# A change to a kernel

A Trainium2 kernel in raw Bass. Each change is traced through the code before it is run; then its result is given, and at the end why.

## The inputs

From the reference program:

~~~python
kernel_name = 'mk_seq_postln_d1_jaxref_r8_b9e803'
~~~

The reference program's inputs, by name, type and shape:

~~~text
L0_attn_input_embeds: bfloat16 [4, 1024, 128]
L0_attn_Wq: bfloat16 [1024, 128]
L0_attn_bq: bfloat16 [1024]
L0_attn_Wk: bfloat16 [1024, 128]
L0_attn_bk: bfloat16 [1024]
L0_attn_Wv: bfloat16 [1024, 128]
L0_attn_bv: bfloat16 [1024]
L0_attn_Wo: bfloat16 [128, 1024]
L0_attn_bo: bfloat16 [128]
L0_ffn_w12: float32 [8, 256, 128]
L0_ffn_w3: float32 [8, 128, 128]
L0_ffn_shared_w1: float32 [512, 128]
L0_ffn_shared_w2: float32 [512, 128]
L0_ffn_shared_w3: float32 [128, 512]
L0_ffn_router_w: float32 [8, 128]
L0_ffn_expert_bias: float32 [8]
~~~

## The kernel

This version passes the check below. Parts that the changes do not touch are left out, as marked.

~~~python
from contextlib import ExitStack
import numpy as np
import concourse.bass as bass
from concourse import mybir
F32 = mybir.dt.float32
F32R = mybir.dt.float32r
BF16 = mybir.dt.bfloat16
ALU = mybir.AluOpType
ACT = mybir.ActivationFunctionType
AX = mybir.AxisListType
P = 128
NB, S, D = 4, 1024, 128
NH, DH = 16, 64
PAIRS = NH // 2
NT = NB * S // P
KT = S // P
NE, FH = 8, 128
NSH = 4
NBLK = NE + NSH
GT = 4
NG = NT // GT
EPS = 1e-5
# ... lines 23 to 32 stand in the diff
    ctx = ExitStack()
    with ctx:
        def sb(name, shape, dt):
# ... lines 36 to 54 stand in the diff
        bkf = sb("bkf", [P, PAIRS], F32)
# ... lines 56 to 62 stand in the diff
        rw_rest = sb("rw_rest", [P, 2, NE], F32)
        ebias = sb("ebias", [P, NE], F32)
        earlier = sb("earlier", [P, NE, NE], F32)
        cos = sb("cos", [P, S], BF16)
        sin = sb("sin", [P, S], BF16)
# ... lines 68 to 75 stand in the diff
        qk_swap = sb("qk_swap", [P, 2, S], BF16)
# ... lines 77 to 87 stand in the diff
        raw_w = sum1[:, 0:2 * NBLK, :]
        attn_tr = qk_raw
# ... lines 90 to 99 left out
        sig, sel, rank, gate = (
            qk_rope[:].rearrange("p a s -> p (a s)").bitcast(F32)[:, NT * NE * k:NT * NE * (k + 1)]
            .rearrange("p (t e) -> p t e", t=NT) for k in range(4))
        above = aug_f[:, 0:NT * NE * NE].rearrange("p (t e f) -> p t e f", t=NT, e=NE)
        equal = aug_g[:, 0:NT * NE * NE].rearrange("p (t e f) -> p t e f", t=NT, e=NE)
# ... lines 105 to 122 stand in the diff
        misc_full = sem("misc_full")
        misc_done = sem("misc_done")
        st_full = sem("st_full")
        exp_done = sem("exp_done")
        pv_done = sem("pv_done")
        rec_done = sem("rec_done")
        norm_done = sem("norm_done")
        hi_done = sem("hi_done")
        hl_done = sem("hl_done")
# ... lines 132 to 137 stand in the diff
        rope0 = sem("rope0")
        w_split = sem("w_split")
# ... lines 140 to 143 left out
        y_full = sem("y_full")
        sum1_done = sem("sum1_done")
# ... lines 146 to 163 left out
        out_ready = sem("out_ready")
        stored = sem("stored")
# ... lines 166 to 186 stand in the diff
                        sp.dma_start(qk_swap[32 * r:32 * r + 32, qk, :],
                                     qk_raw[32 * s:32 * s + 32, qk, :]).then_inc(swap_in, 16)
            def spread(par):
# ... lines 190 to 403 stand in the diff
                                   start=True, stop=True, skip_group_check=True)
# ... lines 405 to 415 stand in the diff
                    T = i * 2 + u
                    if not (last and u == 1):
                        if not (first and u == 0):
# ... lines 419 to 421 left out
                    if not first:
                        pe.wait_ge(sum1_done, T - 1)
# ... lines 424 to 429 left out
            pe.wait_ge(sum1_done, NT)
            def x1_group(G):
                for u in range(GT):
                    if u == 0:
                        pe.wait_ge(x1_done, G * GT + GT)
# ... lines 435 to 437 left out
                    mm = pe.matmul(ring[:, 0, u * P:u * P + P], x1[:, G * GT + u, :], ident[:],
                                   start=True, stop=True, skip_group_check=True)
                mm.then_inc(x1t_full, 1)
# ... lines 441 to 447 stand in the diff
            x1_group(0)
# ... lines 449 to 458 stand in the diff
                for k in range(2):
                    if not (first and c < 2):
                        pe.wait_ge((silu_done, hid_done)[k], i - 1)
                    b = 2 * c + k
                    for part in range(2):
                        mm = pe.matmul(H[c % 2][k], (w_hi, w_lo)[part][:, b, :], x1T[:, bass.ts(G, 512)],
                                       start=(part == 0), stop=(part == 1))
                mm.then_inc(h_full, 1)
            def ffn_down(G, c, gp, first):
                u, part = c // 3, c % 3
                if not (first and u == 0):
                    pe.wait_ge(ac, (G * GT + u - 1) * CHAIN + (4, 8, 9)[part])
                for b in range(4):
                    blk = part * 4 + b
                    o = Y[part][:, b * D:b * D + D] if part < 2 else Y[2][:, 0:D]
                    mm = pe.matmul(o, hid[:, gp, blk, u * P:u * P + P], w3[:, blk, :],
                                   start=(part < 2 or b == 0), stop=(part < 2 or b == 3),
                                   skip_group_check=True)
                mm.then_inc(yp_full, 1)
            def ffn_group(G, gp, first=False, second=False):
                for c in range(NBLK):
                    ffn_up(G, c, first)
                    if not first:
                        if c == 0:
                            pe.wait_ge(hid_done, G * NBLK)
# ... lines 484 to 489 left out
            pe.wait_ge(hid_done, NG * NBLK)
            for c in range(NBLK):
# ... lines 492 to 501 stand in the diff
            dve.wait_ge(ld_qk, 80)
# ... lines 503 to 516 stand in the diff
                dve.tensor_reduce(nmax[:, hp, q:q + 1], ring[:, r, :], AX.X, ALU.max,
                                  negate=True).then_inc(max_done, 1)
            def split_max(hp, head):
                dve.wait_ge(max_done, head * 8 + 8)
                dve.tensor_copy(nmax_hl[:, hp, 0:KT], nmax[:, hp, :]).then_inc(hi_done, 1)
# ... lines 522 to 567 stand in the diff
            dve.wait_ge(r_split, 2)
            dve.tensor_copy(rw[:, 1, :], rw_rest[:, 0, :]).then_inc(r_split, 1)
# ... lines 570 to 573 left out
            dve.wait_ge(w_split, 2)
            def b1(i, first):
# ... lines 576 to 582 stand in the diff
                    dve.wait_ge(stat_done, T + 1)
                    dve.memset(spacer[:], 0.0)
# ... lines 585 to 591 left out
            dve.reciprocal(rstd[:], std[:]).then_inc(ln, 1)
            dve.wait_ge(ln, 1)
            dve.wait_ge(mvc_done, NT)
            dve.scalar_tensor_tensor(shift[:], mv1[:, :, 0], -1.0, rstd[:], ALU.mult, ALU.mult).then_inc(ln, 1)
            dve.wait_ge(ln, 2)
            dve.wait_ge(sum1_done, NT)
            def x1_group(G):
                for u in range(GT):
                    T = G * GT + u
                    dve.tensor_scalar(x1[:, T, :], sum1[:, T, :], rstd[:, bass.ds(T, 1)],
                                      shift[:, bass.ds(T, 1)], ALU.mult, ALU.add).then_inc(x1_done, 1)
# ... lines 603 to 611 left out
            dve.tensor_scalar(rank, sig, 1.0, None, ALU.add).then_inc(rt, 1)
            dve.wait_ge(rt, 1)
            dve.reciprocal(sig, rank).then_inc(rt, 1)
            dve.wait_ge(rt, 2)
            dve.tensor_tensor(sel, sig, ebias[:].unsqueeze(1).to_broadcast([P, NT, NE]),
                              ALU.add).then_inc(rt, 1)
# ... lines 618 to 626 left out
            dve.tensor_tensor(above, above, equal, ALU.add).then_inc(rt, 1)
            dve.wait_ge(rt, 7)
            dve.tensor_reduce(rank, above, AX.X, ALU.add).then_inc(rt, 1)
# ... lines 630 to 636 stand in the diff
                dve.wait_ge(h_full, i + 1)
                dve.wait_ge(silu_done, i + 1)
                dve.tensor_tensor(hid[:, gp, c, :], silu[:, c % 2, :], H2[c % 2], ALU.mult).then_inc(hid_done, 1)
            def down(G, c):
                u, part = c // 3, c % 3
                T = G * GT + u
                dve.wait_ge(yp_full, T * 3 + part + 1)
                n = T * CHAIN + 4 * part
                if part < 2:
                    for b in range(4):
# ... lines 647 to 650 left out
                        ins = dve.scalar_tensor_tensor(acc[:, e % 2, :], Y[part][:, b * D:b * D + D],
                                                       gate[:, T, e:e + 1], src, ALU.mult, ALU.add)
                        ins.then_inc(ac, 1)
# ... lines 654 to 677 left out
            dve.reciprocal(rstd[:], std[:]).then_inc(ln2, 1)
# ... lines 679 to 681 left out
            for T in range(NT):
                ins = dve.tensor_scalar(sum2[:, T, :], sum2[:, T, :], rstd[:, T:T + 1], shift[:, T:T + 1],
                                        ALU.mult, ALU.add)
                if T % GT == GT - 1:
# ... lines 686 to 744 stand in the diff
            body(BODIES - 1, True)
            act.wait_ge(cos_done, 2 * (NB * PAIRS - 1))
            act.wait_ge(swap_in, 128 * NB * PAIRS)
            def b1(i, first):
                for u in range(2):
                    T = i * 2 + u
                    act.wait_ge(tr_full, T + 1)
                    if not first:
                        act.wait_ge(y_full, T - 1)
                    act.activation(attn_tr[:, u, :], ring[:, u, :], ACT.Copy).then_inc(tr_done, 1)
# ... lines 755 to 757 left out
            act.wait_ge(mvc_done, NT)
            act.activation(std[:], mv1[:, :, 1], ACT.Sqrt, bias=eps[:]).then_inc(std_done, 1)
            def x1_group(G):
                act.wait_ge(x1t_full, G + 1)
                act.activation(x1T[:, bass.ts(G, 512)], ring[:, 0, 0:512], ACT.Copy).then_inc(x1t_r, 1)
# ... lines 763 to 769 stand in the diff
                for c in range(NBLK):
                    i = G * NBLK + c
                    act.wait_ge(h_full, i + 1)
                    if not (first and c < 2):
# ... lines 774 to 780 left out
            act.wait_ge(ac, NT * CHAIN)
            act.activation(std[:], mv2[:, :, 1], ACT.Sqrt, bias=eps[:]).then_inc(std_done, 1)
# ... lines 783 to 789 stand in the diff
                    pool.tensor_tensor(qk_swap[:, k, :], qk_swap[:, k, :], sin[:], ALU.mult).then_inc(sin_done, 1)
                if first:
                    pool.wait_ge(aug_in, 96)
                else:
                    pool.wait_ge(aug_in, n * 96)
                for k in range(2):
                    pool.wait_ge(cos_done, (n - 1) * 2 + 1 + k)
                    pool.wait_ge(sin_done, (n - 1) * 2 + 1 + k)
# ... lines 798 to 808 stand in the diff
            pool.tensor_copy(w_hi[:], raw_w).then_inc(w_split, 1)
# ... lines 810 to 857 left out
~~~

## The check

Each version is built for the chip and then run in the instruction-level simulator with its race detector on. The run must end, and the outputs must be finite and agree with the reference within bounds. A version can fail by a data race, a semaphore race, a deadlock, NaN or inf, wrong values, a read of memory that it has not written, or a refusal by the build. The simulator fills memory that was never written with NaN and refuses most reads of bytes that still belong to an earlier tile. The race detector takes semaphore waits and drains, with what follows from them, as order. Queue order serves between TensorE's matmuls and transposes, except in the row-tile case below; on another engine it does not order a compute instruction's write after an earlier compute instruction's read, whatever the distance. It also counts as data races, when nothing orders them, two engines on one PSUM bank and 32-partition quadrant, reads included; two matmuls from different row tiles of one tiling mode into one bank and quadrant; and two Pool instructions in which different Q7 cores both read or both write the same 16 partitions, the cores being counted from each operand's start partition. A wait on an engine's compute instruction covers its earlier compute instructions. Most reads of SBUF or PSUM bytes last written under another tensor's name are refused, padding included.

## Change 1, to the kernel above

~~~diff
--- before.py
+++ after.py
@@ -23,10 +23,22 @@
 SCALE = DH ** -0.5
 BODIES = NB * PAIRS // 2
 LEAD = 12
-PBUF = 4
-PRO_EVACS = 6
+PBUF = 8
+HALF = 512
+PRO_EVACS = 11
 CHAIN = NE + 4
-BODY_EVACS = 10
+BODY_EVACS = 16
+PV_AT = {4: (0, 1), 5: (2, 3), 6: (4,), 7: (5,)}
+PV_LATE = {0: (6,), 1: (7,)}
+def odd_products(t, last):
+    at = {}
+    if t % 2 == 0 and not last:
+        at.update({0: ("q", 0), 2: ("q", 1), 4: ("k", 0), 6: ("k", 1)})
+    if not (last and t == 3):
+        at[10] = ("m", 0)
+    if t % 2 == 0 and not (last and t == 2):
+        at.update({12: ("v", 0), 14: ("v", 1)})
+    return at
 def is_static(x):
     return isinstance(x, int)
 def build(nc, a, out):
@@ -36,19 +48,18 @@
             return ctx.enter_context(nc.sbuf_tensor(name, shape, dt))
         def sem(name):
             return ctx.enter_context(nc.semaphore(name))
-        arena = sb("arena", [P, NT * NH * DH], BF16)
-        attn = arena[:].rearrange("p (b q c) -> p b q c", b=NB, q=KT)
-        attn_t = arena[:].rearrange("p (t c) -> p t c", t=NT)
-        arena_f = arena[:].bitcast(F32)
+        ARENA = NT * NH * DH
+        arena = sb("arena", [P, ARENA + NH * DH], BF16)
+        attn_t = arena[:, 0:ARENA].rearrange("p (t c) -> p t c", t=NT)
+        arena_f = arena[:, 0:ARENA].bitcast(F32)
         hid = arena_f[:, 0:2 * NBLK * 512].rearrange("p (g c t) -> p g c t", g=2, c=NBLK)
         sum2 = arena_f[:, 2 * NBLK * 512:].rearrange("p (t d) -> p t d", t=NT)
         raw_rw = sb("raw_rw", [P, NE], F32)
         xT = sb("xT", [P, NB * S], BF16)
         x1 = xT[:].rearrange("p (t d) -> p t d", t=NT)
         xtok = sb("xtok", [P, NT, D], BF16)
-        wq = sb("wq", [P, NH * DH], BF16)
-        wk = sb("wk", [P, NH * DH], BF16)
-        wv = sb("wv", [P, NH * DH], BF16)
+        wqkv = sb("wqkv", [P, 3, NH * DH], BF16)
+        wq, wk, wv = (wqkv[:, k, :] for k in range(3))
         bq = sb("bq", [P, PAIRS], BF16)
         bk = sb("bk", [P, PAIRS], BF16)
         bqf = sb("bqf", [P, PAIRS], F32)
@@ -56,7 +67,7 @@
         bv = sb("bv", [1, NH * DH], BF16)
         bo = sb("bo", [1, D], BF16)
         wo = sb("wo", [P, PAIRS, D], BF16)
-        w3 = sb("w3", [P, NBLK, D], F32)
+        w3 = wqkv[:].rearrange("p a n -> p (a n)").bitcast(F32).rearrange("p (b d) -> p b d", b=NBLK)
         w_hi = sb("w_hi", [P, 2 * NBLK, FH], F32R)
         w_lo = sb("w_lo", [P, 2 * NBLK, FH], F32R)
         rw = sb("rw", [P, 3, NE], BF16)
@@ -68,8 +79,6 @@
         ident = sb("ident", [P, P], BF16)
         ones = sb("ones", [1, P], BF16)
         eps = sb("eps", [P, 1], F32)
-        zeros = sb("zeros", [2, S], BF16)
-        onesr = sb("onesr", [2, S], BF16)
         q_aug = sb("q_aug", [P, 2, 2, S], BF16)
         k_aug = sb("k_aug", [P, 2, 2, S], BF16)
         qk_raw = sb("qk_raw", [P, 2, S], BF16)
@@ -77,11 +86,11 @@
         qk_cos = sb("qk_cos", [P, 2, S], BF16)
         qk_rope = sb("qk_rope", [P, 2, S], BF16)
         vt = sb("vt", [P, 2, KT, 2, DH + 1], BF16)
-        prob = sb("prob", [P, PBUF, S], BF16)
+        prob = sb("prob", [P, PBUF, HALF], BF16)
         nmax = sb("nmax", [P, 2, KT], F32)
         nmax_hl = sb("nmax_hl", [P, 2, 2 * KT], BF16)
         nmax_t = sb("nmax_t", [2 * KT, P], BF16)
-        recip = sb("recip", [P, 2, KT], F32)
+        recip = sb("recip", [P, KT // 2], F32)
         aug_f = q_aug[:].rearrange("p a b s -> p (a b s)").bitcast(F32)
         aug_g = k_aug[:].rearrange("p a b s -> p (a b s)").bitcast(F32)
         sum1 = sb("sum1", [P, NT, D], F32)
@@ -105,18 +114,21 @@
         silu = prob[:].rearrange("p a s -> p (a s)").bitcast(F32)[:, 0:1024].rearrange("p (a s) -> p a s", a=2)
         acc = sb("acc", [P, 2, D], F32)
         pS = ctx.enter_context(nc.psum_tensor("pS", [P, 2, 512], F32))
-        pO = ctx.enter_context(nc.psum_tensor("pO", [P, 2, 512], F32))
+        pY = ctx.enter_context(nc.psum_tensor("pY", [P, 2, 512], F32))
         ring = ctx.enter_context(nc.psum_tensor("ring", [P, 2, 1024], F32))
-        o_view = pO[:, :, 0:4 * (DH + 1)].rearrange("p a (q c) -> p a q c", q=4)
+        odd = pY[:, 1, :]
+        o_view = pY[:, 0, 0:4 * (DH + 1)].rearrange("p (q c) -> p q c", q=4)
+        odd_m = pY[0:2 * KT, 1, 0:P // 2].bitcast(BF16)
         ld_qk = sem("ld_qk")
         ld_v = sem("ld_v")
         ld_rope = sem("ld_rope")
         ld_w = sem("ld_w")
         ld_b = sem("ld_b")
+        ld_w3 = sem("ld_w3")
         ld_id = sem("ld_id")
         aug_zero = sem("aug_zero")
+        memz = sem("memz")
         consts = sem("consts")
-        aug_ones = sem("aug_ones")
         bias_f = sem("bias_f")
         score_full = sem("score_full")
         max_done = sem("max_done")
@@ -132,6 +144,7 @@
         mrow_in = sem("mrow_in")
         swap_in = sem("swap_in")
         aug_in = sem("aug_in")
+        bias_done = sem("bias_done")
         cos_done = sem("cos_done")
         sin_done = sem("sin_done")
         rope_done = sem("rope_done")
@@ -166,21 +179,17 @@
         block = ctx.enter_context(nc.Block())
         ROWS = [slice(0, DH), slice(DH, P)]
         MROW = [DH, 0]
+        ZROW = DH + 2
         @block.sync
         def _(sp):
-            sp.dma_start(wq[:], a["wqT"]).then_inc(ld_qk, 16)
+            sp.dma_start(wq, a["wqT"]).then_inc(ld_qk, 16)
             sp.dma_start(xT[:, 0:S], a["xT"][:, 0:S]).then_inc(ld_qk, 16)
             sp.dma_start(bq[:], a["bqT"]).then_inc(ld_qk, 16)
             sp.dma_start(bk[:], a["bkT"]).then_inc(ld_qk, 16)
-            sp.dma_start(wk[:], a["wkT"]).then_inc(ld_qk, 16)
+            sp.dma_start(wk, a["wkT"]).then_inc(ld_qk, 16)
             sp.dma_start(cos[:], a["cos"]).then_inc(ld_rope, 16)
             sp.dma_start(sin[:], a["sin"]).then_inc(ld_rope, 16)
-            sp.wait_ge(consts, 1)
-            sp.wait_ge(aug_zero, 1)
-            for par in range(2):
-                for h in range(2):
-                    sp.dma_start(k_aug[MROW[h]:MROW[h] + 2, par, h, :], onesr[:]).then_inc(aug_ones, 16)
-            def swap(n):
+            def swap():
                 for qk in range(2):
                     for r in range(4):
                         s = r ^ 1
@@ -190,214 +199,171 @@
                 for h in range(2):
                     sp.dma_start(q_aug[ROWS[h], par, h, :], qk_rope[ROWS[h], 0, :]).then_inc(aug_in, 16)
                     sp.dma_start(k_aug[ROWS[h], par, h, :], qk_rope[ROWS[h], 1, :]).then_inc(aug_in, 16)
-                    sp.dma_start(q_aug[MROW[h]:MROW[h] + 2, par, h, :], zeros[:]).then_inc(aug_in, 16)
+                    sp.dma_start(q_aug[MROW[h]:MROW[h] + 2, par, h, :],
+                                 k_aug[ZROW:ZROW + 2, par, 0, :]).then_inc(aug_in, 16)
             def maxima(par, h):
                 for part in range(2):
                     sp.dma_start(q_aug[MROW[h] + part:MROW[h] + part + 1, par, h, :],
                                  nmax_t[KT * part:KT * part + KT, :]).then_inc(mrow_in, 16)
-            sp.wait_ge(misc_done, 2)
-            swap(0)
-            sp.dma_start(wv[:], a["wvT"]).then_inc(ld_v, 16)
+            sp.wait_ge(rope0, 2)
+            swap()
+            sp.dma_start(wv, a["wvT"]).then_inc(ld_v, 16)
             sp.dma_start(bv[:], a["bv"]).then_inc(ld_v, 16)
             sp.dma_start(ident[:], a["ident"]).then_inc(ld_id, 16)
+            sp.wait_ge(aug_zero, 1)
+            sp.wait_ge(rope0, 8)
+            spread(0)
             sp.dma_start(xT[:, S:], a["xT"][:, S:]).then_inc(ld_qk, 16)
-            sp.wait_ge(rope0, 6)
-            spread(0)
-            sp.wait_ge(misc_done, 5)
-            swap(1)
-            sp.wait_ge(misc_done, 6)
+            sp.wait_ge(bias_done, 2)
+            swap()
+            sp.wait_ge(misc_done, PRO_EVACS)
             maxima(0, 0)
             sp.dma_start(xtok[:], a["xtok"]).then_inc(ld_b, 16)
             sp.dma_start(bo[:], a["bo"]).then_inc(ld_b, 16)
             sp.dma_start(wo[:], a["woT"]).then_inc(ld_b, 16)
             sp.dma_start(raw_w, a["w_upT"]).then_inc(ld_w, 16)
-            sp.dma_start(w3[:], a["w_downT"]).then_inc(ld_b, 16)
             sp.dma_start(raw_rw[:], a["rwT"]).then_inc(ld_b, 16)
             sp.dma_start(ebias[:], a["ebias"]).then_inc(ld_b, 16)
             sp.dma_start(earlier[:], a["earlier"]).then_inc(ld_b, 16)
             def body(j, last=False):
+                evacs = j * BODY_EVACS + PRO_EVACS
                 for t in range(4):
                     g = j * 4 + t
-                    e0 = j * BODY_EVACS + PRO_EVACS + 5 * (t // 2)
-                    if t % 2 == 0:
-                        n = j * 2 + t // 2
-                        par = (t // 2 + 1) % 2
-                        if not (last and t == 2):
-                            if t or not is_static(j) or j:
-                                sp.wait_ge(st_full, g * 16)
-                            sp.wait_ge(rope_done, n * 2 + 2)
-                            spread(par)
-                        if not last:
-                            sp.wait_ge(misc_done, e0 + 2)
-                            swap(0)
-                        evac = e0 + (0 if last else 2)
-                        if last:
-                            evac = j * BODY_EVACS + PRO_EVACS + (0 if t == 0 else 3)
-                    else:
-                        evac = e0 + 4
-                        if last:
-                            evac = j * BODY_EVACS + PRO_EVACS + 2
-                    if last and t == 3:
-                        continue
-                    sp.wait_ge(misc_done, evac + 1)
-                    maxima(((t + 1) % 4) // 2, (t + 1) % 2)
+                    n = j * 2 + t // 2
+                    order = sorted(odd_products(t, last).items())
+                    if t % 2 == 0 and not (last and t == 2):
+                        if not (is_static(j) and j == 0 and t == 0):
+                            sp.wait_ge(st_full, g * 16)
+                        sp.wait_ge(rope_done, n * 2 + 2)
+                        spread((t // 2 + 1) % 2)
+                    if t % 2 == 0 and not last:
+                        sp.wait_ge(bias_done, n * 2 + 4)
+                        swap()
+                    for i, (_, (kind, _)) in enumerate(order):
+                        if kind == "m":
+                            sp.wait_ge(misc_done, evacs + i + 1)
+                            maxima(((t + 1) % 4) // 2, (t + 1) % 2)
+                    evacs = evacs + len(order)
             body(0)
             with sp.Fori(1, BODIES - 1) as j:
                 body(j)
             body(BODIES - 1, True)
+            sp.wait_ge(misc_done, (BODIES - 1) * BODY_EVACS + PRO_EVACS + 5)
+            sp.dma_start(w3, a["w_downT"]).then_inc(ld_w3, 16)
             for g in range(NG):
                 sp.wait_ge(out_ready, g + 1)
                 sp.dma_start(out[:, g * GT:(g + 1) * GT, :], sum2[:, g * GT:(g + 1) * GT, :]).then_inc(stored, 16)
             sp.wait_ge(stored, 16 * NG)
-        def extras(t, last):
-            e = []
-            if t % 2 == 0 and not last:
-                e += [(0, "q"), (1, "k")]
-            if not (last and t == 3):
-                e += [(4, "m")]
-            if t % 2 == 0 and not (last and t == 2):
-                e += [(6, "v")]
-            return e
-        def jobs(last):
-            js = []
-            for t in range(4):
-                for kt in range(KT):
-                    if not (last and 8 * t + kt + LEAD >= 32):
-                        js.append((t, kt, "max"))
-                    js += [(t, kt, kind) for at, kind in extras(t, last) if at == kt]
-            return js
-        def job_after(j, js, i):
-            kinds = [k == "max" for _, _, k in js]
-            if i < 0:
-                return max_done, j * 32 + LEAD + 1 + i
-            if kinds[i]:
-                return max_done, j * 32 + LEAD + sum(kinds[:i + 1])
-            return misc_done, j * BODY_EVACS + PRO_EVACS + (i + 1 - sum(kinds[:i + 1]))
         @block.tensor
         def _(pe):
-            def score_mm(r, par, h, q):
-                for half in range(2):
-                    mm = pe.matmul(ring[:, r, half * 512:half * 512 + 512],
-                                   q_aug[:, par, h, q * P:q * P + P],
-                                   k_aug[:, par, h, half * 512:half * 512 + 512], start=True, stop=True)
-                mm.then_inc(score_full, 1)
-            def proj_mm(r, w, n_b, n_p):
-                for half in range(2):
-                    mm = pe.matmul(ring[:, r, half * 512:half * 512 + 512], w[:, bass.ts(n_p, P)],
-                                   xT[:, bass.ds(n_b * S + half * 512, 512)], start=True, stop=True)
-                mm.then_inc(misc_full, 1)
-            def v_mm(r, n_b, n_p):
-                for kt in range(KT):
-                    o = ring[:, r, kt * P:kt * P + P]
-                    pe.matmul(o, xT[:, bass.ds(n_b * S + kt * P, P)], wv[:, bass.ts(n_p, P)],
+            def score_mm(r, par, h, q, half):
+                mm = pe.matmul(ring[:, r, half * 512:half * 512 + 512], q_aug[:, par, h, q * P:q * P + P],
+                               k_aug[:, par, h, half * 512:half * 512 + 512], start=True, stop=True)
+                if half:
+                    mm.then_inc(score_full, 1)
+            def qk_mm(kind, half, n_b, n_p):
+                w = wq if kind == "q" else wk
+                pe.matmul(odd, w[:, bass.ts(n_p, P)], xT[:, bass.ds(n_b * S + half * 512, 512)],
+                          start=True, stop=True).then_inc(misc_full, 1)
+            def v_mm(half, n_b, n_p):
+                for k in range(4):
+                    o = pY[:, 1, k * P:k * P + P]
+                    pe.matmul(o, xT[:, bass.ds(n_b * S + half * 512 + k * P, P)], wv[:, bass.ts(n_p, P)],
                               start=True, stop=False, skip_group_check=True)
                     mm = pe.matmul(o, ones[:], bv[:, bass.ts(n_p, P)], start=False, stop=True,
                                    skip_group_check=True)
                 mm.then_inc(misc_full, 1)
-            def max_tr(r, head_par):
-                pe.transpose(ring[0:2 * KT, r, 0:P // 2].bitcast(BF16), nmax_hl[:, head_par, :],
-                             ident[:]).then_inc(misc_full, 1)
-            def pv_mm(par, h, kt, first_write):
-                for q in range(KT):
-                    mm = pe.matmul(o_view[:, q // 4, q % 4, :], prob[:, kt % PBUF, q * P:q * P + P],
-                                   vt[:, par, kt, h, :], start=(kt == 0 and q % 4 == 0),
-                                   stop=(kt == KT - 1), skip_group_check=True)
+            def max_tr(head_par):
+                pe.transpose(odd_m, nmax_hl[:, head_par, :], ident[:]).then_inc(misc_full, 1)
+            def pv_mm(par, h, qh, kt):
+                for q in range(4):
+                    mm = pe.matmul(o_view[:, q, :], prob[:, kt, q * P:q * P + P], vt[:, par, kt, h, :],
+                                   start=(kt == 0 and q == 0), stop=(kt == KT - 1), skip_group_check=True)
                 mm.then_inc(pv_done, 1)
             pe.wait_ge(ld_qk, 80)
-            proj_mm(0, wq, 0, 0)
-            proj_mm(1, wk, 0, 0)
+            qk_mm("q", 0, 0, 0)
+            for i, (kind, half) in enumerate((("q", 1), ("k", 0), ("k", 1))):
+                pe.wait_ge(misc_done, i + 1)
+                qk_mm(kind, half, 0, 0)
             pe.wait_ge(ld_v, 32)
             pe.wait_ge(consts, 1)
-            pe.wait_ge(misc_done, 1)
-            v_mm(0, 0, 0)
-            pe.wait_ge(misc_done, 2)
-            proj_mm(1, wq, 0, 1)
-            pe.wait_ge(misc_done, 3)
-            proj_mm(0, wk, 0, 1)
+            for half in range(2):
+                pe.wait_ge(misc_done, 4 + half)
+                v_mm(half, 0, 0)
+            for i, (kind, half) in enumerate((("q", 0), ("q", 1), ("k", 0), ("k", 1))):
+                pe.wait_ge(misc_done, 6 + i)
+                qk_mm(kind, half, 0, 1)
             pe.wait_ge(aug_in, 96)
-            pe.wait_ge(aug_ones, 64)
-            for m in range(KT):
-                if m == 0:
-                    pe.wait_ge(misc_done, 4)
-                elif m == 1:
-                    pe.wait_ge(misc_done, 5)
-                else:
+            for m in range(LEAD):
+                if m == KT + 2:
+                    pe.wait_ge(ld_id, 16)
+                    pe.wait_ge(hl_done, 1)
+                    pe.wait_ge(misc_done, PRO_EVACS - 1)
+                    max_tr(0)
+                if m >= 2:
                     pe.wait_ge(max_done, m - 1)
-                score_mm((m + 1) % 2, 0, 0, m)
-            pe.wait_ge(ld_id, 16)
-            pe.wait_ge(hl_done, 1)
-            pe.wait_ge(max_done, 7)
-            max_tr(1, 0)
-            for m in range(KT, LEAD):
-                if m == KT:
-                    pe.wait_ge(max_done, KT)
-                elif m == KT + 1:
-                    pe.wait_ge(misc_done, 6)
-                else:
-                    pe.wait_ge(max_done, m - 1)
-                score_mm(m % 2, 0, 1, m - KT)
+                for half in range(2):
+                    score_mm(m % 2, 0, m // KT, m % KT, half)
             pe.wait_ge(ld_qk, 96)
             def body(j, last=False):
-                js = jobs(last)
-                at = [0]
-                def ring_slot():
-                    i = at[0]
-                    at[0] += 1
-                    s, n = job_after(j, js, i - 2)
-                    pe.wait_ge(s, n)
-                    return i % 2
+                evacs = j * BODY_EVACS + PRO_EVACS
                 for t in range(4):
                     g = j * 4 + t
                     par, h = t // 2, t % 2
-                    ex = extras(t, last)
-                    for kt in range(KT):
-                        first = is_static(j) and j == 0 and t == 0 and kt == 0
-                        if kt == 0:
+                    extra = odd_products(t, last)
+                    for s in range(16):
+                        qh, kt = s // 8, s % 8
+                        e = g * 16 + s
+                        begin = is_static(j) and j == 0 and t == 0
+                        if s == 0:
                             pe.wait_ge(mrow_in, g * 32 + 32)
-                        if not first:
-                            pe.wait_ge(exp_done, g * 16 + 2 * kt - 1)
-                        pe.matmul(pS[:, 0, :], k_aug[:, par, h, kt * P:kt * P + P],
-                                  q_aug[:, par, h, 0:512], start=True, stop=True).then_inc(st_full, 1)
-                        m = 8 * t + kt + LEAD
+                        if not (begin and s < 2):
+                            pe.wait_ge(exp_done, e - 1)
+                        pe.matmul(pS[:, s % 2, :], k_aug[:, par, h, kt * P:kt * P + P],
+                                  q_aug[:, par, h, qh * HALF:qh * HALF + HALF],
+                                  start=True, stop=True).then_inc(st_full, 1)
+                        m = 8 * t + s // 2 + LEAD
                         if not (last and m >= 32):
                             t1 = (m // 8) % 4
-                            if t1 % 2 == 0 and m % 8 == 0:
-                                pe.wait_ge(aug_in, (j * 2 + t // 2) * 96 + 192)
-                            score_mm(ring_slot(), t1 // 2, t1 % 2, m % 8)
-                        if not first:
-                            pe.wait_ge(exp_done, g * 16 + 2 * kt)
-                        pe.matmul(pS[:, 1, :], k_aug[:, par, h, kt * P:kt * P + P],
-                                  q_aug[:, par, h, 512:1024], start=True, stop=True).then_inc(st_full, 1)
-                        if kt:
-                            if kt == 1 and not (is_static(j) and j == 0 and t == 0):
-                                pe.wait_ge(norm_done, g)
-                            pv_mm(par, h, kt - 1, False)
-                        elif not first:
-                            pv_mm((t - 1) % 4 // 2, (t - 1) % 2, KT - 1, False)
-                        for step, kind in ex:
-                            if step != kt:
-                                continue
-                            if kind in "qk":
-                                nb = (j + 1) // 4
-                                np_ = (j + 1) % 4 * 2 + t // 2
-                                proj_mm(ring_slot(), wq if kind == "q" else wk, nb, np_)
+                            if s % 2 == 0:
+                                if t1 % 2 == 0 and m % 8 == 0:
+                                    pe.wait_ge(aug_in, (j * 2 + t // 2) * 96 + 192)
+                                pe.wait_ge(max_done, j * 32 + m - 1)
+                            score_mm(m % 2, t1 // 2, t1 % 2, m % 8, s % 2)
+                        if not (begin and qh == 0):
+                            tp = (t - 1) % 4 if qh == 0 else t
+                            for k in PV_LATE.get(kt, ()):
+                                pv_mm(tp // 2, tp % 2, 1 - qh, k)
+                        for k in PV_AT.get(kt, ()):
+                            if k == 0 and not (begin and qh == 0):
+                                pe.wait_ge(norm_done, g * 2 + qh)
+                            pv_mm(par, h, qh, k)
+                        if s in extra:
+                            kind, half = extra[s]
+                            if kind == "m":
+                                pe.wait_ge(hl_done, g + 2)
+                            pe.wait_ge(misc_done, evacs)
+                            evacs = evacs + 1
+                            if kind == "m":
+                                max_tr((t + 1) % 2)
                             elif kind == "v":
                                 if t == 0:
-                                    v_mm(ring_slot(), j // 4, j % 4 * 2 + 1)
+                                    v_mm(half, j // 4, j % 4 * 2 + 1)
                                 else:
-                                    v_mm(ring_slot(), (j + 1) // 4, (j + 1) % 4 * 2)
+                                    v_mm(half, (j + 1) // 4, (j + 1) % 4 * 2)
                             else:
-                                pe.wait_ge(hl_done, g + 2)
-                                max_tr(ring_slot(), (t + 1) % 2)
+                                qk_mm(kind, half, (j + 1) // 4, (j + 1) % 4 * 2 + t // 2)
                 if last:
-                    pe.wait_ge(exp_done, g * 16 + 16)
-                    pv_mm(1, 1, KT - 1, False)
+                    for i, late in sorted(PV_LATE.items()):
+                        pe.wait_ge(exp_done, g * 16 + 15 + i)
+                        for k in late:
+                            pv_mm(1, 1, 1, k)
             body(0)
             with pe.Fori(1, BODIES - 1) as j:
                 body(j)
             body(BODIES - 1, True)
-            pe.wait_ge(norm_done, NB * NH)
-            pe.wait_ge(ld_b, 112)
+            pe.wait_ge(norm_done, NB * NH * 2)
+            pe.wait_ge(ld_b, 96)
             def b1_tr(T, r):
                 for c in range(PAIRS):
                     mm = pe.matmul(ring[:, r, c * P:c * P + P], attn_t[:, T, c * P:c * P + P], ident[:],
@@ -405,11 +371,11 @@
                 mm.then_inc(tr_full, 1)
             def b1_proj(T, r):
                 for c in range(PAIRS):
-                    pe.matmul(pO[:, r, 0:D], attn_tr[:, r, c * P:c * P + P], wo[:, c, :],
+                    pe.matmul(pY[:, r, 0:D], attn_tr[:, r, c * P:c * P + P], wo[:, c, :],
                               start=(c == 0), stop=False)
-                pe.matmul(pO[:, r, 0:D], ones[:], bo[:], start=False, stop=True).then_inc(y_full, 1)
+                pe.matmul(pY[:, r, 0:D], ones[:], bo[:], start=False, stop=True).then_inc(y_full, 1)
             pe.wait_ge(max_done, NB * NH * KT)
-            pe.wait_ge(misc_done, (BODIES - 1) * BODY_EVACS + PRO_EVACS + 4)
+            pe.wait_ge(misc_done, (BODIES - 1) * BODY_EVACS + PRO_EVACS + 5)
             b1_tr(0, 0)
             def b1_body(i, first, last):
                 for u in range(2):
@@ -441,7 +407,7 @@
                 pe.wait_ge(x1t_b, G + 1)
                 for u in range(GT):
                     for part in range(3):
-                        mm = pe.matmul(pO[:, 0, bass.ds((G * GT + u) * NE, NE)],
+                        mm = pe.matmul(pY[:, 0, bass.ds((G * GT + u) * NE, NE)],
                                        x1Tb[:, u * P:u * P + P], rw[:, part, :],
                                        start=(part == 0), stop=(part == 2), skip_group_check=True)
                 mm.then_inc(logit_full, 1)
@@ -449,10 +415,11 @@
             with pe.Fori(1, NG) as G:
                 x1_group(G)
             pe.wait_ge(w_split, 2)
+            pe.wait_ge(ld_w3, 16)
             pe.wait_ge(x1t_r, NG)
             pe.wait_ge(x1t_b, NG)
             pe.wait_ge(eneg_done, 1)
-            Y = [pO[:, 0, :], pO[:, 1, :], ring[:, 1, 512:1024]]
+            Y = [pY[:, 0, :], pY[:, 1, :], ring[:, 1, 512:1024]]
             H = [(pS[:, 0, :], pS[:, 1, :]), (ring[:, 0, 0:512], ring[:, 0, 512:1024])]
             def ffn_up(G, c, first):
                 i = G * NBLK + c
@@ -492,10 +459,12 @@
                 ffn_down(NG - 1, c, 1, False)
         @block.vector
         def _(dve):
-            dve.memset(k_aug[:].rearrange("p a b s -> p (a b s)").bitcast(F32), 0.0)
-            dve.memset(q_aug[:].rearrange("p a b s -> p (a b s)").bitcast(F32), 0.0).then_inc(aug_zero, 1)
-            dve.memset(zeros[:], 0.0)
-            dve.memset(onesr[:], 1.0)
+            dve.memset(k_aug[:].rearrange("p a b s -> p (a b s)").bitcast(F32), 0.0).then_inc(memz, 1)
+            dve.memset(q_aug[:].rearrange("p a b s -> p (a b s)").bitcast(F32), 0.0)
+            dve.wait_ge(memz, 1)
+            for h in range(2):
+                ins = dve.memset(k_aug[MROW[h]:MROW[h] + 2, :, h, :], 1.0)
+            ins.then_inc(aug_zero, 1)
             dve.memset(ones[:], 1.0)
             dve.memset(eps[:], EPS)
             dve.memset(vt[:, :, :, :, DH:DH + 1], 1.0).then_inc(consts, 1)
@@ -503,14 +472,19 @@
             dve.tensor_copy(bqf[:], bq[:])
             dve.tensor_copy(bkf[:], bk[:]).then_inc(bias_f, 1)
             dve.wait_ge(ld_rope, 32)
-            dve.wait_ge(misc_done, 2)
+            dve.wait_ge(bias_f, 1)
             for k in range(2):
+                dve.wait_ge(misc_done, 2 * k + 2)
+                dve.tensor_scalar(qk_raw[:, k, :], qk_raw[:, k, :], (bqf, bkf)[k][:, 0:1], None,
+                                  ALU.add).then_inc(rope0, 1)
+            for k in range(2):
+                dve.wait_ge(rope0, k + 1)
                 dve.tensor_tensor(qk_cos[:, k, :], qk_raw[:, k, :], cos[:], ALU.mult).then_inc(rope0, 1)
             dve.wait_ge(swap_in, 128)
             for k in range(2):
                 dve.tensor_tensor(qk_swap[:, k, :], qk_swap[:, k, :], sin[:], ALU.mult).then_inc(rope0, 1)
-            dve.wait_ge(rope0, 4)
             for k in range(2):
+                dve.wait_ge(rope0, 5 + k)
                 dve.tensor_tensor(qk_rope[:, k, :], qk_cos[:, k, :], qk_swap[:, k, :], ALU.add).then_inc(rope0, 1)
             def row_max(r, hp, q, count):
                 dve.wait_ge(score_full, count)
@@ -522,46 +496,42 @@
                 dve.wait_ge(hi_done, head + 1)
                 dve.tensor_tensor(nmax_hl[:, hp, KT:2 * KT], nmax[:, hp, :], nmax_hl[:, hp, 0:KT],
                                   ALU.subtract).then_inc(hl_done, 1)
-            def normalise(head, b, col):
-                dve.wait_ge(pv_done, head * 8 + 8)
-                rec = recip[:].rearrange("p z (a q) -> p z a q", a=2)[:, 0]
-                dve.reciprocal(rec, o_view[:, :, :, DH]).then_inc(rec_done, 1)
-                dve.wait_ge(rec_done, head + 1)
-                dve.tensor_tensor(attn[:, b, :, bass.ds(col, DH)].rearrange("p (a q) c -> p a q c", a=2),
-                                  o_view[:, :, :, 0:DH],
-                                  rec.unsqueeze(3).to_broadcast([P, 2, 4, DH]),
+            def normalise(half, at):
+                dve.wait_ge(pv_done, half * 8 + 8)
+                dve.reciprocal(recip[:], o_view[:, :, DH]).then_inc(rec_done, 1)
+                dve.wait_ge(rec_done, half + 1)
+                to = arena[:, bass.ds(at, 4 * NH * DH)].rearrange("p (q c) -> p q c", q=4)[:, :, 0:DH]
+                dve.tensor_tensor(to, o_view[:, :, 0:DH], recip[:].unsqueeze(2).to_broadcast([P, 4, DH]),
                                   ALU.mult).then_inc(norm_done, 1)
             for m in range(LEAD):
                 if m == KT:
                     split_max(0, 0)
-                row_max((m + 1) % 2 if m < KT else m % 2, m // 8, m % 8, m + 1)
+                row_max(m % 2, m // 8, m % 8, m + 1)
+            QROWS = 4 * NH * DH
             def body(j, last=False):
-                js = jobs(last)
-                i = 0
+                here = j // 4 * (KT * NH * DH) + j % 4 * (4 * DH)
+                before = (j - 1) // 4 * (KT * NH * DH) + (j - 1) % 4 * (4 * DH)
+                if not is_static(j):
+                    here, before = dve.snap(here), dve.snap(before)
                 for t in range(4):
                     g = j * 4 + t
-                    for kt in range(KT):
-                        m = 8 * t + kt + LEAD
-                        while i < len(js) and js[i][2] != "max":
-                            i += 1
+                    for u in range(KT):
+                        m = 8 * t + u + LEAD
                         if not (last and m >= 32):
-                            row_max(i % 2, (m // 8) % 2, m % 8, j * 32 + m + 1)
-                            i += 1
-                        if kt == 3 and not (last and t == 3):
+                            row_max(m % 2, (m // 8) % 2, m % 8, j * 32 + m + 1)
+                        if u == 0 and not (is_static(j) and j == 0 and t == 0):
+                            normalise(g * 2 - 1, (here + (t - 1) * DH if t else before + 3 * DH) + QROWS)
+                        if u == 3 and not (last and t == 3):
                             split_max((t + 1) % 2, g + 1)
-                        if kt == 0 and not (is_static(j) and j == 0 and t == 0):
-                            if t:
-                                b, col = j // 4, j % 4 * 256 + (t - 1) * DH
-                            else:
-                                b, col = (j - 1) // 4, (j - 1) % 4 * 256 + 3 * DH
-                            normalise(g - 1, b, col)
+                        if u == 4:
+                            normalise(g * 2, here + t * DH)
                 if last:
-                    normalise(g, j // 4, j % 4 * 256 + 3 * DH)
+                    normalise(g * 2 + 1, here + 3 * DH + QROWS)
             body(0)
             with dve.Fori(1, BODIES - 1) as j:
                 body(j)
             body(BODIES - 1, True)
-            dve.wait_ge(ld_b, 112)
+            dve.wait_ge(ld_b, 96)
             dve.tensor_copy(rw[:, 0, :], raw_rw[:]).then_inc(r_split, 1)
             dve.wait_ge(r_split, 1)
             dve.tensor_tensor(rw_rest[:, 0, :], raw_rw[:], rw[:, 0, :], ALU.subtract).then_inc(r_split, 1)
@@ -576,7 +546,7 @@
                 for u in range(2):
                     T = i * 2 + u
                     dve.wait_ge(y_full, T + 1)
-                    dve.tensor_tensor(sum1[:, T, :], pO[:, u, 0:D], xtok[:, T, :], ALU.add).then_inc(sum1_done, 1)
+                    dve.tensor_tensor(sum1[:, T, :], pY[:, u, 0:D], xtok[:, T, :], ALU.add).then_inc(sum1_done, 1)
                     dve.wait_ge(sum1_done, T + 1)
                     dve.memset(spacer[:], 0.0)
                     dve.bn_stats(stat[:, u, :], sum1[:, T, :]).then_inc(stat_done, 1)
@@ -630,7 +600,7 @@
             dve.wait_ge(rt, 8)
             dve.scalar_tensor_tensor(gate, rank, 1.5, sig, ALU.is_lt, ALU.mult).then_inc(rt, 1)
             dve.wait_ge(rt, 9)
-            Y = [pO[:, 0, :], pO[:, 1, :], ring[:, 1, 512:1024]]
+            Y = [pY[:, 0, :], pY[:, 1, :], ring[:, 1, 512:1024]]
             H2 = [pS[:, 1, :], ring[:, 0, 512:1024]]
             def up(G, c, gp):
                 i = G * NBLK + c
@@ -686,59 +656,51 @@
                     ins.then_inc(out_ready, 1)
         @block.scalar
         def _(act):
-            def evac_qk(r, k, col):
-                act.activation(qk_raw[:, k, :], ring[:, r, :], ACT.Identity,
-                               bias=(bqf, bkf)[k][:, bass.ds(col, 1)]).then_inc(misc_done, 1)
-            def evac_v(r, par):
-                act.activation(vt[:, par, :, :, 0:DH], ring[:, r, :].rearrange("p (k h c) -> p k h c", k=KT, h=2),
-                               ACT.Copy).then_inc(misc_done, 1)
-            def evac_m(r):
-                act.activation(nmax_t[:], ring[0:2 * KT, r, 0:P // 2].bitcast(BF16), ACT.Copy).then_inc(misc_done, 1)
-            act.wait_ge(bias_f, 1)
-            act.wait_ge(misc_full, 1)
-            evac_qk(0, 0, 0)
-            act.wait_ge(misc_full, 2)
-            evac_qk(1, 1, 0)
-            act.wait_ge(misc_full, 3)
-            act.wait_ge(consts, 1)
-            evac_v(0, 0)
-            act.wait_ge(misc_full, 4)
-            act.wait_ge(swap_in, 128)
-            act.wait_ge(rope0, 2)
-            evac_qk(1, 0, 1)
-            act.wait_ge(misc_full, 5)
-            evac_qk(0, 1, 1)
-            act.wait_ge(misc_full, 6)
-            evac_m(1)
+            def evac(kind, half, par):
+                if kind == "m":
+                    act.activation(nmax_t[:], odd_m, ACT.Copy).then_inc(misc_done, 1)
+                elif kind == "v":
+                    act.activation(vt[:, par, 4 * half:4 * half + 4, :, 0:DH],
+                                   odd.rearrange("p (k h c) -> p k h c", k=4, h=2),
+                                   ACT.Copy).then_inc(misc_done, 1)
+                else:
+                    act.activation(qk_raw[:, 0 if kind == "q" else 1, half * 512:half * 512 + 512], odd,
+                                   ACT.Copy).then_inc(misc_done, 1)
+            pro = ([("q", 0), ("q", 1), ("k", 0), ("k", 1), ("v", 0), ("v", 1)]
+                   + [("q", 0), ("q", 1), ("k", 0), ("k", 1), ("m", 0)])
+            for i, (kind, half) in enumerate(pro):
+                act.wait_ge(misc_full, i + 1)
+                if i == 4:
+                    act.wait_ge(consts, 1)
+                if i == 6:
+                    act.wait_ge(swap_in, 128)
+                    act.wait_ge(rope0, 4)
+                evac(kind, half, 0)
             def body(j, last=False):
-                js = jobs(last)
-                e = j * BODY_EVACS + PRO_EVACS
+                evacs = j * BODY_EVACS + PRO_EVACS
                 for t in range(4):
                     g = j * 4 + t
-                    for kt in range(KT):
-                        for half in range(2):
-                            if half == 0 and not (is_static(j) and j == 0 and t == 0 and kt < PBUF):
-                                act.wait_ge(pv_done, g * 8 + kt - PBUF + 1)
-                            act.wait_ge(st_full, g * 16 + 2 * kt + half + 1)
-                            act.activation(prob[:, kt % PBUF, half * 512:half * 512 + 512], pS[:, half, :],
-                                           ACT.Exp, scale=SCALE).then_inc(exp_done, 1)
-                        for i, (tt, kk, kind) in enumerate(js):
-                            if (tt, kk) != (t, kt) or kind == "max":
-                                continue
-                            e = e + 1
-                            act.wait_ge(misc_full, e)
-                            if kind == "q" or kind == "k":
-                                if kind == "q":
-                                    act.wait_ge(cos_done, (j * 2 + t // 2) * 2 + 2)
-                                    act.wait_ge(swap_in, (j * 2 + t // 2) * 128 + 256)
-                                evac_qk(i % 2, 0 if kind == "q" else 1, (j + 1) % 4 * 2 + t // 2)
-                            elif kind == "v":
-                                if not (is_static(j) and j == 0 and t == 0):
-                                    act.wait_ge(pv_done, g * 8)
-                                evac_v(i % 2, (t // 2 + 1) % 2)
-                            else:
+                    n = j * 2 + t // 2
+                    extra = odd_products(t, last)
+                    for s in range(16):
+                        e = g * 16 + s
+                        if not (is_static(j) and j == 0 and t == 0 and s < PBUF):
+                            act.wait_ge(pv_done, e - PBUF + 1)
+                        act.wait_ge(st_full, e + 1)
+                        act.activation(prob[:, s % PBUF, :], pS[:, s % 2, :], ACT.Exp,
+                                       scale=SCALE).then_inc(exp_done, 1)
+                        if s in extra:
+                            kind, half = extra[s]
+                            evacs = evacs + 1
+                            if kind == "q" and half == 0:
+                                act.wait_ge(cos_done, n * 2 + 2)
+                                act.wait_ge(swap_in, n * 128 + 256)
+                            if kind == "v" and half == 0 and not (is_static(j) and j == 0 and t == 0):
+                                act.wait_ge(pv_done, g * 16)
+                            if kind == "m":
                                 act.wait_ge(mrow_in, g * 32 + 32)
-                                evac_m(i % 2)
+                            act.wait_ge(misc_full, evacs)
+                            evac(kind, half, (t // 2 + 1) % 2)
             body(0)
             with act.Fori(1, BODIES - 1) as j:
                 body(j)
@@ -763,7 +725,7 @@
             with act.Fori(0, NG) as G:
                 x1_group(G)
             act.wait_ge(logit_full, NG)
-            act.activation(sig.rearrange("p t e -> p (t e)"), pO[:, 0, 0:NT * NE], ACT.Exp,
+            act.activation(sig.rearrange("p t e -> p (t e)"), pY[:, 0, 0:NT * NE], ACT.Exp,
                            scale=-1.0).then_inc(eneg_done, 1)
             H1 = [pS[:, 0, :], ring[:, 0, 0:512]]
             def group(G, first=False):
@@ -783,7 +745,13 @@
         @block.gpsimd
         def _(pool):
             def rotate(n, first):
+                col = n % PAIRS
                 for k in range(2):
+                    pool.tensor_tensor(qk_raw[:, k, :], qk_raw[:, k, :],
+                                       (bq, bk)[k][:, bass.ds(col, 1)].to_broadcast([P, S]),
+                                       ALU.add).then_inc(bias_done, 1)
+                for k in range(2):
+                    pool.wait_ge(bias_done, (n - 1) * 2 + 1 + k)
                     pool.tensor_tensor(qk_cos[:, k, :], qk_raw[:, k, :], cos[:], ALU.mult).then_inc(cos_done, 1)
                 pool.wait_ge(swap_in, n * 128 + 128)
                 for k in range(2):
@@ -798,11 +766,11 @@
                     pool.tensor_tensor(qk_rope[:, k, :], qk_cos[:, k, :], qk_swap[:, k, :],
                                        ALU.add).then_inc(rope_done, 1)
             pool.wait_ge(ld_rope, 32)
-            pool.wait_ge(rope0, 6)
-            pool.wait_ge(misc_done, 5)
+            pool.wait_ge(rope0, 8)
+            pool.wait_ge(misc_done, PRO_EVACS - 1)
             rotate(1, True)
             with pool.Fori(2, NB * PAIRS) as n:
-                pool.wait_ge(misc_done, (n - 2) * (BODY_EVACS // 2) + PRO_EVACS + 2)
+                pool.wait_ge(misc_done, (n - 2) * (BODY_EVACS // 2) + PRO_EVACS + 4)
                 pool.wait_ge(rope_done, (n - 2) * 2 + 2)
                 rotate(n, False)
             pool.wait_ge(ld_w, 16)
~~~

### Trace

Step 1. Hunks in order.
- Constants: PBUF 8, HALF 512, PRO_EVACS 11, BODY_EVACS 16, PV_AT/PV_LATE, `odd_products`.
- Buffers: `arena` grows by 1024 columns; wq/wk/wv become views of `wqkv`; `w3` becomes an F32 view of it; `zeros`/`onesr` go; `prob` is [P,8,512]; `recip` is [P,4].
- PSUM: `pO` becomes `pY`, bank 0 for PV, bank 1 (`odd`) for projections, V and max transposes. `ring` is left to scores.
- Semaphores: `ld_w3`, `memz`, `bias_done` in, `aug_ones` out.
- SP: zero rows come from `k_aug`, new swap/spread/maxima counts, late w3 load.
- PE: new prologue, body and tail.
- DVE: memsets, prologue bias, halved normalise.
- ACT: evacuations without bias.
- Pool: bias add in `rotate`.

Step 2. Augmentation rows. `memset(k_aug..., 0.0).then_inc(memz, 1)`, then `wait_ge(memz, 1)`, then ones at partitions 64:66 (h=0) and 0:2 (h=1). The write after write is ordered. `aug_zero` sits on the second ones memset and covers the q_aug memset. Is the zero source really zero? `k_aug[ZROW:ZROW+2, par, 0, :]` is rows 66:68 of h=0. Spread writes rows 0:64 there and the ones lie at 64:66, so neither touches 66:68. SP waits `aug_zero` before `spread(0)`. Sound.

Step 3. Evacuation counts. A non-last body has t=0: q2,k2,m,v2 = 7; t=1: 1; t=2: 7; t=3: 1; total 16. The last has 3+1+1+0 = 5, matching `PRO_EVACS + 5`. The prologue has 4+2+4+1 = 11. PE waits misc_done 1,2,3, then 4,5, then 6..9, then 10 before `max_tr(0)`; the body starts at 11. Each write of bank 1 therefore follows the previous ACT read of it, and each ACT read waits misc_full of its own index. No bank conflict on `odd`.

Step 4. DVE prologue. rope0 runs 1,2 (bias), 3,4 (cos), 5,6 (sin), 7,8 (add). Bias waits misc_done 2 and 4, after both halves of q and of k. SP swaps after rope0 2. ACT's seventh evacuation overwrites qk_raw after `swap_in` 128 and rope0 4. The add waits 5+k, covering its cos too. bqf/bkf are read after `bias_f` 1. All ordered.

Step 5. Pool rotate. `rotate(1)` waits rope0 8 and misc_done 10 (k half 1 is the tenth). bias_done reaches 2, and cos waits (n-1)*2+1+k = 1,2. bq/bk loads are ordered through DVE's ld_qk wait and rope0. In the loop, n=2 waits 15, which is body 0's four q/k evacuations; n=3 waits 23 = 11+8+4; n=31 waits 247 = 11+14*16+12. SP's second swap waits bias_done 2; body 0 t=0 waits 4, t=2 waits 6. Could ACT overwrite qk_raw early? It waits cos_done n*2+2 and swap_in n*128+256: at j=0, t=0 these are 2 and 256, i.e. rotate(1) and both first swaps. In the bodies qk_swap is refilled only after bias_done, which Pool increments after its rope_done wait. Total swaps are 2+30 = 32, agreeing with `128 * NB * PAIRS`.

Step 6. Scores. Row m uses slot m%2 and PE waits max_done m-1, so row m-2 is read. The halves go at even and odd s; score_full is raised on half 1 only, and row_max waits m+1. In the prologue m=10 precedes with `max_tr(0)`; DVE splits head 0 after rows 0..7, which need nothing later. In the body, row 8t+15 is issued at s=6,7, DVE splits at u=3, and PE asks for hl_done at s=10. No cycle. The h=0/h=1 boundary needs aug_in 192 at j=0, s=8; SP has already issued the second spread there. The last body's t=0 wants 3072 = 32 spreads, which is all of them.

Step 7. Exp and PV. At step e PE waits exp_done e-1, so exps through e-2 are done and pS[s%2] is free. PV k at kt=4 is 0,1 (needs exps through kt 2), at 5 is 2,3 (exactly through 3), at 6 is 4, at 7 is 5, at next 0 is 6, at next 1 is 7: each available. The tail waits g*16+15 and +16 for 6 and 7. prob slot kt is rewritten by exp e after pv_done e-7, meaning PV e-8 is complete; with e=8 that is 1, issued at s=4. PV order equals slot order, so the count identifies the slot. No deadlock: PV e-8 always lies in an earlier PE step.

Step 8. Bank 0 and recip. PV k=0 waits norm_done g*2+qh. At qh=1 this is normalise(2g), which DVE runs at u=4 after PVs finished at s=9; PE asks at s=12. At qh=0 it is normalise(2g-1), run at u=0, needing the PVs of s=0,1; PE asks at s=4. Does the next reciprocal overwrite recip while the earlier multiply reads it? DVE queue order would not serve, but multiply → norm_done → PV → pv_done → reciprocal does. Only the first PV of a half clears the bank's bits, and as the Trainium skill's PSUM page states, later start=False columns overwrite where the bit is clear, so the four 65-column groups hold.

Step 9. vt. Evacuation at t=0 writes par 1 after pv_done g*16, all earlier heads. Readers at t=2 come after PE's t=1 wait for misc_done, which counts both V halves. t=2 to the next body goes likewise through t=3's max product. The last body has m at t=1 also.

Step 10. Arena addresses. Largest at = 3*8192 + 3*256 + 192 + 4096 = 29632; plus 4096 gives 33728, within 33792. Rows q step 1024, matching `attn_t`. Negative `before` occurs only at j=0, where it is unused. In the loop the snapped expressions keep the same maximum, so the slice stays inside.

Step 11. w3 over wqkv: 3*1024 bf16 is 1536 F32 = 12*128, exact. SP waits all evacuations, so every projection has read its weights; PE waits `ld_w3` 16 before the FFN. ld_b now has six DMAs = 96, and both printed waits say 96. Lines left out might hold another ld_b wait; the printed ones agree.

Step 12. nmax, nmax_hl and nmax_t. nmax for head g+3 is written at t+1, u=4, after a score that PE issued behind hl_done g+2. nmax_hl rewrites follow score_full of matmuls behind the old transpose. nmax_t is rewritten after mrow_in g*32+32. At the tail, `norm_done` 128, max_done 512 and misc_done +5 free pY, ring and the arena before phase b1. silu still fits the unchanged prob bytes.

Step 13. Numerics and legality. Q/K are rounded to bf16 before the bias is added rather than after: one extra bf16 rounding, a small shift. Pool touches only SBUF; DVE's multiply has one PSUM input.

Step 14. No fault has been found. The riskiest new access is exp's overwrite of prob with PVs delayed into the next half; `act.wait_ge(pv_done, e - PBUF + 1)` closes it. Remaining doubt lies in unseen lines and in the added rounding. The forecast is a pass.

Verdict before the run: it passes the check (chance of passing: 83 in 100).

### Result

The version passed the check.

## Why change 1 passed

A near version deadlocked:

~~~text
DeadlockException: Deadlock detected!
simulate(): machine quiescent with 54 timeline(s) still parked — deadlock:
  core 0 I-2401: parked on SemWait { wait: SyncWait { sync_type: semaphore, id: 114, ant_name: Some("misc_done"), wait_mode: sem_ge_imm, wait_value: Some(257), wait_reg: None }, receive_overhead_ns: 29 }
  core 0 I-2419: parked on Devi
~~~

From that version to this one:

~~~diff
--- before.py
+++ after.py
@@ -249,5 +249,5 @@
                 body(j)
             body(BODIES - 1, True)
-            sp.wait_ge(misc_done, (BODIES - 1) * BODY_EVACS + PRO_EVACS + 6)
+            sp.wait_ge(misc_done, (BODIES - 1) * BODY_EVACS + PRO_EVACS + 5)
             sp.dma_start(w3, a["w_downT"]).then_inc(ld_w3, 16)
             for g in range(NG):
@@ -376,5 +376,5 @@
                 pe.matmul(pY[:, r, 0:D], ones[:], bo[:], start=False, stop=True).then_inc(y_full, 1)
             pe.wait_ge(max_done, NB * NH * KT)
-            pe.wait_ge(misc_done, (BODIES - 1) * BODY_EVACS + PRO_EVACS + 6)
+            pe.wait_ge(misc_done, (BODIES - 1) * BODY_EVACS + PRO_EVACS + 5)
             b1_tr(0, 0)
             def b1_body(i, first, last):
~~~

The place most open to error is the last `misc_done` count, because `sp` and `pe` both block on it as a literal.

`misc_done` rises once per evacuation. The prologue gives `PRO_EVACS` = 11. `BODIES` is 4 * 8 // 2 = 16, so 15 full bodies give 15 * 16 = 240. In the last body `odd_products(t, True)` gives m, v, v at t=0, m at t=1, m at t=2 and nothing at t=3, which is 5. The total is 256, and `(BODIES - 1) * BODY_EVACS + PRO_EVACS + 5` asks for 251 + 5 = 256.

The near version asked for `+ 6`, which is 257, and the message shows a wait on `misc_done` parked at `wait_value: Some(257)`. No instruction is left to supply that increment. The message does not name the engine of I-2401; both waits had the same value, so each would park for ever. Behind them stand `w_downT`, with its `ld_w3`, and `b1_tr(0, 0)`, so the later work likely parks in turn.

The rule, that a wait above the total of increments never returns, follows from the code's count and is confirmed by the message. The waits still cover every evacuation: `w3` overwrites the weights only after the last projection was read out, and bank 1 of `pY` is free for the next phase; `ring` is freed by the `max_done` wait.

On a chip. No chip run of this version is shown, and a pass in the simulator leaves that open.

The trace in hindsight. The forecast was right. Step 3 decided it: it counted 3+1+1+0 = 5 and matched that to `PRO_EVACS + 5`; steps 11 and 12 used that count for the late load and the tail.

Step 6 has one false phrase, "The h=0/h=1 boundary needs aug_in 192". The wait stands under `t1 % 2 == 0 and m % 8 == 0`; at j=0, s=8, m is 16 and t1 is 2, so it is the boundary between head pairs (a change of par). The number 192 is right. Step 7 says that the PVs 0 and 1 at kt=4 need the exps through kt 2; they need them only through kt 1, and through kt 2 is what the wait has made available.

Step 11 noted that left-out lines might hold another `ld_b` wait. The pass settles that doubt and the one about the added rounding, for this check's inputs and in the simulator.

To carry over. When a change alters how many evacuations a loop's shortened last trip makes, recount that trip by hand and compare the total with every literal wait placed after the loop: one too many parks its engine for ever.
